# Two pre-normalised graph message-passing layers with residuals and an MLP

A Trainium2 kernel in raw Bass, and a series of changes to it. Each change is traced through the code, then its result is given.

The node features stay in `xres`, and each layer normalises them into `tbl3`, which SP stores chunk by chunk to `table_dram[L]` so that GpSimd can gather source rows by the indices in `stage`. Edges are handled in `ROUNDS` rounds of five sections: ScalarE stages indices and columns, TensorE multiplies gathered rows by one-hot windows, and VectorE adds each window into `agg`. After the first layer TensorE multiplies `agg` by the centred `w0T`, VectorE updates `xres` and normalises it again through `hbuf`. The second layer adds edge-attribute products, applies Relu, sums in the same way and ends in a two-matrix MLP. Counting semaphores such as `chunk_ready`, `chunk_stored`, `idx_staged` and `layer_done` order the engines, and a branch on `far` handles edges outside the windows.

## The inputs

The reference program's inputs, by name, type and shape:

~~~text
x: float32 [12500, 64]
src: int32 [400000]
dst: int32 [400000]
edge_attr_32: float32 [400000, 32]
edge_weight: float32 [400000]
L0_gnn_weight: float32 [64, 64]
L0_gnn_b: float32 [64]
L1_gnn_We: float32 [32, 64]
L1_gnn_be: float32 [64]
L1_gnn_W1: float32 [64, 64]
L1_gnn_b1: float32 [64]
L1_gnn_W2: float32 [64, 64]
L1_gnn_b2: float32 [64]
~~~

## The kernel

This version passes the check below. Parts that the changes do not touch are left out, as marked.

~~~python
import concourse.bass as bass
from concourse import mybir
from contextlib import ExitStack
def gnn_preln_two_layers(nc, x, src, dst, edge_attr, edge_weight, w0, b0, we, be, w1, b1, w2, b2, out):
    fp32, fp16, bf16, i32 = mybir.dt.float32, mybir.dt.float16, mybir.dt.bfloat16, mybir.dt.int32
    ALU = mybir.AluOpType
    ACT = mybir.ActivationFunctionType
    AX = mybir.AxisListType
    N, D = x.shape
    E, ED = edge_attr.shape
    P = 128
    NP = 125
    NC = N // NP
    TILES, SECTIONS = 5, 5
    LOG_W = 5
    WINDOW = 2 ** LOG_W
    TPR = TILES * SECTIONS
    SEC_E = TILES * P
    ROUNDS = E // (TPR * P)
    RE = TPR * P
    NSEC = ROUNDS * SECTIONS
    HI = 392
    HG, HP = 4, 98
    GEN = 500
    NGEN = N // GEN
    FAR = 20000.0
    CH, CHC = 10, NC // 10
    PARTS = 3
    LOOKS = SECTIONS - 1
    LC = NC // LOOKS
    LAST = SECTIONS - 1
    EPS = 1e-5
    EARLY = 3
    MG = 5
    LOADS = 2 + 3 + 2 + 2 + TILES - 1
    GROUP4 = 4
    W_ACT = 23
    assert NP * NC == N and ROUNDS * RE == E and ROUNDS <= P and LC * LOOKS == NC and LC * P * 2 == NC * D and NGEN * GEN == N and HP * HG * WINDOW >= N
    meta_dram = nc.dram_tensor("section_meta", (NSEC + ROUNDS,), i32, kind="Internal").ap()
    deg_dram = nc.dram_tensor("degrees", (HG * HP * WINDOW,), fp32, kind="Internal").ap()
    table_dram = [nc.dram_tensor(f"table{L}", (N, D), fp32, kind="Internal").ap() for L in range(2)]
    ea_view = edge_attr.rearrange("(r s p j) d -> r s p (j d)", s=SECTIONS, p=P, j=TILES)
    ctx = ExitStack()
    with ctx:
        def sb(name, shape, dt=fp32):
            return ctx.enter_context(nc.sbuf_tensor(name, shape, dt))
        def sem(name):
            return ctx.enter_context(nc.semaphore(name))
# ... lines 49 to 91 left out
        PAD = WINDOW // 2
# ... lines 93 to 100 left out
        def ohb_of(s):
            return flat_msg[:, s * (HI + 2):s * (HI + 2) + HI + 1]
# ... lines 103 to 118 left out
        ps = ctx.enter_context(nc.psum_tensor("ps", [P, 8, 512], fp32))
        def tr_bank(s):
            return ps[:, s % 2, :]
        def mbank(s):
            return ps[:, 2 + s % 3, 0:TILES * D]
        def win(s):
            return ps[0:D, 7, s * WINDOW:(s + 1) * WINDOW]
# ... lines 126 to 129 left out
        diag_zeroed = sem("diag_zeroed")
        consts_ready = sem("consts_ready")
        meta_ready, meta_stored, meta_loaded = sem("meta_ready"), sem("meta_stored"), sem("meta_loaded")
        rel_ready, srcf_ready = sem("rel_ready"), sem("srcf_ready")
        edge_tr, edge_ev = sem("edge_tr"), sem("edge_ev")
        hist_ready, degmm_done, degs_ready = sem("hist_ready"), sem("degmm_done"), sem("degs_ready")
        deg_stored, deg_loaded = sem("deg_stored"), sem("deg_loaded")
        agg_zeroed = sem("agg_zeroed")
        flag_ready = sem("flag_ready")
        xc_ready, sq_ready = sem("xc_ready"), sem("sq_ready")
        chunk_ready, chunk_stored = sem("chunk_ready"), sem("chunk_stored")
        var_ready, sd_ready = sem("var_ready"), sem("sd_ready")
        dve_step, act_step, pool_step = sem("dve_step"), sem("act_step"), sem("pool_step")
        idx_staged, pool_turn = sem("idx_staged"), sem("pool_turn")
        gathered = [sem(f"gathered{s}") for s in range(SECTIONS)]
        cols_staged, act_turn = sem("cols_staged"), sem("act_turn")
        onehot_ready, summed, relued = sem("onehot_ready"), sem("summed"), sem("relued")
        agg_done, added = sem("agg_done"), sem("added")
        first_part = sem("first_part")
        id_staged, hot_ready, looked, row_ready = sem("id_staged"), sem("hot_ready"), sem("looked"), sem("row_ready")
        ea_loaded = [sem(f"ea_loaded{s}") for s in range(SECTIONS)]
        ea_tr, ea_ev, ea_prod = sem("ea_tr"), sem("ea_ev"), sem("ea_prod")
        w0_tr, w0_ev = sem("w0_tr"), sem("w0_ev")
        mid_mm, mid_ev = sem("mid_mm"), sem("mid_ev")
        ht_mm, ht_ev = sem("ht_mm"), sem("ht_ev")
        z1_mm, z1_ev, z2_mm, z2_ev = sem("z1_mm"), sem("z1_ev"), sem("z2_mm"), sem("z2_ev")
        out_stored = sem("out_stored")
        gp_dst = sem("gp_dst")
        gp_ready = [sem(f"gp_ready{k}") for k in range(3)]
        gp_oh, gp_mm, gp_add = ([sem(f"{n}{k}") for k in range(3)] for n in ("gp_oh", "gp_mm", "gp_add"))
        gp_idx, gp_got, gp_msg = ([sem(f"{n}{k}") for k in range(2)] for n in ("gp_idx", "gp_got", "gp_msg"))
        gp_ea, gp_tr, gp_ev, gp_prod, gp_sum, gp_relu = (sem(n) for n in ("gp_ea", "gp_tr", "gp_ev", "gp_prod", "gp_sum", "gp_relu"))
        gp_step, layer_done = sem("gp_step"), sem("layer_done")
        iota_copied = sem("iota_copied")
        hist_step, sign_step = sem("hist_step"), sem("sign_step")
        block_ready, blocks_ready, over_ready, w0c_ready = (sem(n) for n in ("block_ready", "blocks_ready", "over_ready", "w0c_ready"))
        gp_row, gp_turn = sem("gp_row"), sem("gp_turn")
        gp_step2 = [sem(f"gp_shift{k}") for k in range(2)]
        def wait(eng, s, n):
            if not isinstance(n, int) or n > 0:
                eng.wait_ge(s, n)
        def linker(eng, s):
            count = [0]
            def link(ins):
                count[0] += 1
                ins.then_inc(s, 1)
                eng.wait_ge(s, count[0])
            return link
        def rounds(eng, body):
            body(0, True, False)
            with eng.Fori(1, ROUNDS - 1) as i:
                body(i, False, False)
            body(ROUNDS - 1, False, True)
        def rows_in(L, s, i):
            tiles = TILES - 1 if s == LAST else TILES
            return i * (16 * tiles) + 16 * (TILES + L * (TILES + (ROUNDS - 1) * tiles))
        def looks(L, i, step):
            return LOOKS * (L * ROUNDS + i) + step
        def look_of(i, s, first, last):
            if s == LAST:
                return None if last else (i + 1, 0)
            return (i, s + 1) if s + 1 < LOOKS and not first else None
        def one(i):
            return bass.ds(i, 1) if not isinstance(i, int) else slice(i, i + 1)
        def edge_rows(a):
            return a.rearrange("(r e) -> r e", e=RE)
        EDGE_T = [(a, k, min(GROUP4, TPR - k)) for a in range(3) for k in range(0, TPR, GROUP4)]
        HT_T = NC // GROUP4
        NMG = NC // MG
        PAIRS = -(-NC // (2 * GROUP4))
        def halves(n):
            return min(2, NC // GROUP4 - 2 * n)
        block = ctx.enter_context(nc.Block())
        @block.sync
        def _(sp):
# ... lines 205 to 207 left out
            sp.dma_start(wgt_e, edge_rows(edge_weight)).then_inc(ld_wgt, 16)
            sp.dma_start(w0_s[:, :], w0).then_inc(ld_par, 16)
            sp.dma_start(w1_s[:, :], w1).then_inc(ld_par, 16)
            for n, b in enumerate((b0, b2, be)):
                sp.dma_start(rows[:, n, :], b.partition_broadcast(NP)).then_inc(ld_par, 16)
            for h in range(2):
                sp.dma_start(b1_c[h * D:(h + 1) * D, :], b1.rearrange("(d o) -> d o", o=1)).then_inc(ld_par, 16)
            sp.wait_ge(diag_zeroed, 1)
            for h in range(2):
                sp.dma_start(w2_s[h * D:(h + 1) * D, h, :], w2).then_inc(ld_par, 16)
            for j in range(TILES - 1):
                sp.dma_start(we_s[j * ED:(j + 1) * ED, j, :], we).then_inc(ld_par, 16)
            sp.wait_ge(meta_ready, 1)
            sp.dma_start(meta_dram[0:NSEC].rearrange("(r s) -> r s", s=SECTIONS), meta_i[:, :]).then_inc(meta_stored, 16)
# ... lines 222 to 227 left out
            def general_dst(k, after, n):
                sp.wait_ge(after, n)
                for s in range(SECTIONS):
                    sp.dma_start(left_i[:, :, s * TILES:(s + 1) * TILES].bitcast(i32),
                                 dst.rearrange("(r s p j) -> s p r j", s=SECTIONS, p=P, j=TILES)[s]).then_inc(gp_dst, 16)
# ... lines 233 to 238 left out
            def store_table(L):
                t = table_dram[L].rearrange("(p c) d -> p c d", c=NC)
                for c in range(CH):
                    sp.wait_ge(chunk_ready, L * CH + c + 1)
                    sp.dma_start(t[:, c * CHC:(c + 1) * CHC, :], tbl3[:, c * CHC:(c + 1) * CHC, :]).then_inc(chunk_stored, 16)
            store_table(0)
            with sp.If(far > 0):
                general_dst(1, agg_done, NSEC)
            store_table(1)
            def load_round(i, first, last):
                for s in range(SECTIONS):
                    if not first:
                        sp.wait_ge(ea_tr, 2 * (i * SECTIONS + s - SECTIONS + 1))
                    sp.dma_start(ea[:, s, :], ea_view[i, s]).then_inc(ea_loaded[s], 16)
# ... lines 253 to 260 left out
            for c in range(CH):
                sp.wait_ge(z2_ev, -(-(c + 1) * CHC // (2 * GROUP4)))
                sp.dma_start(o[:, c * CHC:(c + 1) * CHC, :], xres[:, c * CHC:(c + 1) * CHC, :]).then_inc(out_stored, 16)
            sp.wait_ge(out_stored, 16 * CH)
        @block.gpsimd
        def _(pool):
            link = linker(pool, pool_step)
            link(nc.gpsimd.memset(we_s[:, :, :], 0.0))
            nc.gpsimd.memset(w2_s[:, :, :], 0.0).then_inc(diag_zeroed, 1)
            link(nc.gpsimd.iota(iota_g[:, :], pattern=[[1, GEN]], base=0, channel_multiplier=0,
                                allow_small_or_imprecise_dtypes=True))
# ... lines 272 to 275 left out
            nc.gpsimd.affine_select(out=ident[:, :], in_=ident[:, :], compare_op=ALU.not_equal, fill=1.0, base=0,
                                    pattern=[[-1, P]], channel_multiplier=1).then_inc(consts_ready, 1)
            pool.wait_ge(block_ready, 1)
            for n in range(LOG_W):
                size = float(WINDOW >> (n + 1))
# ... lines 281 to 287 left out
            pool.sem_inc(blocks_ready, 1)
            pool.wait_ge(ld_x, 16)
            half = D // 2
            link(nc.gpsimd.tensor_tensor(tbl3[:, :, 0:half], xres[:, :, 0:half], xres[:, :, half:D], ALU.add))
# ... lines 292 to 295 left out
            for c in range(CH):
                cs = slice(c * CHC, (c + 1) * CHC)
                nc.gpsimd.tensor_tensor(xres[:, cs, :], xres[:, cs, :],
                                        mean[:, cs].unsqueeze(2).to_broadcast([NP, CHC, D]),
                                        ALU.subtract).then_inc(xc_ready, 1)
            for c in range(CH):
                cs = slice(c * CHC, (c + 1) * CHC)
                pool.wait_ge(xc_ready, c + 1)
                nc.gpsimd.tensor_tensor(hbuf[:, cs, :], xres[:, cs, :], xres[:, cs, :], ALU.mult).then_inc(sq_ready, 1)
            pool.wait_ge(edge_ev, len(EDGE_T))
            pool.wait_ge(over_ready, 1)
            pool.wait_ge(rel_ready, 2)
            nc.gpsimd.memset(agg[0:D, :], 0.0).then_inc(agg_zeroed, 1)
            pool.wait_ge(flag_ready, 1)
            far = pool.value_load(flag_i[0:1, 0:1], min_val=0, max_val=1)
            def gather(L, s, j, done):
                nc.gpsimd.indirect_dma_start(
                    out=g[:, s, j, :], out_offset=None, in_=table_dram[L][:, :],
                    in_offset=bass.IndirectOffsetOnAxis(ap=stage[:, s, j:j + 1], axis=0)).then_inc(done, 16)
            for L in range(2):
                pool.wait_ge(chunk_stored, 16 * CH * (L + 1))
                def gather_round(i, first, last):
                    for s in range(SECTIONS):
                        pool.wait_ge(idx_staged, (i + L * ROUNDS) * SECTIONS + s + 1)
                        pool.sem_inc(pool_turn, 1)
                        for j in range(TILES if first or s < LAST else TILES - 1):
                            gather(L, s, j, gathered[s])
                rounds(pool, gather_round)
                with pool.If(far > 0):
                    with pool.Fori(0, ROUNDS) as i:
                        pool.wait_ge(gp_idx[L], i + 1)
                        pool.sem_inc(pool_turn, 1)
                        for k in range(TPR):
                            gather(L, k // TILES, k % TILES, gp_got[L])
        @block.scalar
        def _(act):
            link = linker(act, act_step)
            act.wait_ge(consts_ready, 1)
            act.wait_ge(ld_src, 16)
            nc.scalar.copy(src_e, src_e.bitcast(i32)).then_inc(srcf_ready, 1)
            act.wait_ge(rel_ready, 2)
            link(nc.scalar.activation(hit_act, rel_b[:, :], ACT.Relu, bias=half_off[0:ROUNDS, WINDOW:WINDOW + 1],
                                      accum_out=over[:, :]))
            act.sem_inc(over_ready, 1)
            for s in range(SECTIONS):
                for w in range(W_ACT, WINDOW + 1):
                    n = s * (WINDOW + 1 - W_ACT) + w - W_ACT
                    wait(act, sign_step, n - 1)
                    nc.scalar.activation(hit_act[:, n % 2 * SEC_E:(n % 2 + 1) * SEC_E], rel_b[:, s * SEC_E:(s + 1) * SEC_E],
                                         ACT.Sign, bias=half_off[0:ROUNDS, w:w + 1],
                                         accum_out=signs[:, s, w - W_ACT:w - W_ACT + 1]).then_inc(sign_step, 1)
            for n, (a, k, m) in enumerate(EDGE_T):
                act.wait_ge(edge_tr, n + 1)
                to = (rel, idx, wgt)[a]
                nc.scalar.copy(to[:, :, k:k + m].rearrange("p r k -> p k r"),
                               ps[:, n % 4, 0:m * ROUNDS].rearrange("p (k r) -> p k r", r=ROUNDS)).then_inc(edge_ev, 1)
            act.wait_ge(w0_tr, 1)
            nc.scalar.copy(w0T[:, 0:D], ps[0:D, 7, 0:D]).then_inc(w0_ev, 1)
            def deviations(L):
                def root(c):
                    cs = slice(c * CHC, (c + 1) * CHC)
                    act.wait_ge(var_ready, L * (CH + 1) + c + 1)
                    nc.scalar.activation(rstd[:, cs], rstd[:, cs], ACT.Sqrt).then_inc(sd_ready, 1)
                for c in range(CH):
                    if L == 1:
                        act.wait_ge(xc_ready, CH + c + 1)
                        nc.scalar.activation(hbuf[:, c * CHC:(c + 1) * CHC, :], xres[:, c * CHC:(c + 1) * CHC, :],
                                             ACT.Square).then_inc(sq_ready, 1)
                    if c >= 1:
                        root(c - 1)
                root(CH - 1)
            deviations(0)
            act.wait_ge(flag_ready, 1)
            far = act.value_load(flag_i[0:1, 0:1], min_val=0, max_val=1)
            def stage_section(i, s):
                nc.scalar.copy(stage[:, s:s + 1, :], idx[:, one(i), s * TILES:(s + 1) * TILES]).then_inc(idx_staged, 1)
                nc.scalar.copy(cols[:, s:s + 1, :, :], relw[:, one(i), :, s * TILES:(s + 1) * TILES]).then_inc(cols_staged, 1)
            def stage_id(i):
                nc.scalar.copy(id_col[:, :], idx[:, one(i), TPR - 1:TPR].rearrange("p o k -> p (o k)")).then_inc(id_staged, 1)
            act.wait_ge(edge_ev, len(EDGE_T))
            for s in range(SECTIONS):
                stage_section(0, s)
            act.wait_ge(var_ready, CH + 1)
            nc.scalar.activation(norm[:, :], norm[:, :], ACT.Sqrt).then_inc(sd_ready, 1)
            def stage_round(i, first, last):
                if not last:
                    for s in range(SECTIONS):
                        act.wait_ge(agg_done, i * SECTIONS + s + 1)
                        act.sem_inc(act_turn, 1)
                        stage_section(i + 1, s)
                        if s == 0:
                            stage_id(i + 1)
            def first_parts(L):
                act.wait_ge(chunk_stored, 16 * CH * (L + 1))
                for c in range(CH):
                    cs = slice(c * CHC, (c + 1) * CHC)
                    nc.scalar.copy(planes[:, 0, cs, :], tbl3[:, cs, :]).then_inc(first_part, 1)
            first_parts(0)
            rounds(act, stage_round)
            deviations(1)
            aggc = agg[0:D, 0:N].rearrange("f (p c) -> f c p", c=NC)
            for n in range(HT_T):
                act.wait_ge(ht_mm, n + 1)
                nc.scalar.copy(aggc[:, n * GROUP4:(n + 1) * GROUP4, :],
                               ps[0:D, n % 4, 0:GROUP4 * NP].rearrange("f (c p) -> f c p", p=NP)).then_inc(ht_ev, 1)
            def evacuate(q, s, trd, evd, slot):
                t = tr_bank(s)
                act.wait_ge(trd, 2 * q + 2)
                nc.scalar.copy(eaT[:, slot, 0, :], t[:, 0:P]).then_inc(evd, 1)
                nc.scalar.copy(eaT[0:ED, slot, 1, :], t[0:ED, P:2 * P]).then_inc(evd, 1)
            act.wait_ge(layer_done, 1)
            for s in range(SECTIONS):
                stage_section(0, s)
            evacuate(0, 0, ea_tr, ea_ev, 0)
            first_parts(1)
            def act_round(i, first, last):
                for s in range(SECTIONS):
                    q = i * SECTIONS + s
                    act.wait_ge(summed, q + 1)
                    nc.scalar.activation(msg[:, s, :, :], msg[:, s, :, :], ACT.Relu).then_inc(relued, 1)
                    if not (last and s == SECTIONS - 1):
                        act.wait_ge(ea_prod, q + 1)
                        evacuate(q + 1, (s + 1) % SECTIONS, ea_tr, ea_ev, ((s + 1) % SECTIONS) % 2)
                    if not last:
                        stage_section(i + 1, s)
                        if s == 0:
                            stage_id(i + 1)
            rounds(act, act_round)
            with act.If(far > 0):
                with act.Fori(0, ROUNDS) as i:
                    for s in range(SECTIONS):
                        q = i * SECTIONS + s
                        evacuate(q, s, gp_tr, gp_ev, s % 2)
                        act.wait_ge(gp_sum, q + 1)
                        nc.scalar.activation(msg[:, s, :, :], msg[:, s, :, :], ACT.Relu).then_inc(gp_relu, 1)
            for n in range(PAIRS):
                act.wait_ge(z1_mm, n + 1)
                if n >= 1:
                    act.wait_ge(z2_mm, n)
                h = D * halves(n)
                nc.scalar.activation(r1[0:h, 0:GROUP4 * NP], ps[0:h, n % 2, 0:GROUP4 * NP], ACT.Relu,
                                     bias=b1_c[0:h, 0:1]).then_inc(z1_ev, 1)
        @block.vector
        def _(dve):
            link = linker(dve, dve_step)
            def mul(o, a, b, op=ALU.mult):
                return nc.vector.tensor_tensor(o, a, b, op)
            dve.wait_ge(ld_dst, 16)
            ds3 = dst_e.bitcast(i32).rearrange("r (s e) -> r s e", s=SECTIONS)
            rel3 = rel_e.rearrange("r (s e) -> r s e", s=SECTIONS)
            link(nc.vector.tensor_reduce(lo[:, :], ds3, AX.X, ALU.min))
            mul(rel3, ds3, lo[:, :].unsqueeze(2).to_broadcast([ROUNDS, SECTIONS, SEC_E]), ALU.subtract).then_inc(rel_ready, 1)
            nc.vector.tensor_copy(meta_i[:, :], lo[:, :]).then_inc(meta_ready, 1)
            dve.wait_ge(rel_ready, 1)
# ... lines 450 to 452 left out
            link(nc.vector.tensor_copy(bh[:, :], block_i[:, :]))
            nc.vector.scalar_tensor_tensor(bl[:, :], bh[:, :], -float(WINDOW), lo[:, :], ALU.mult, ALU.add).then_inc(block_ready, 1)
            def variance(L, c):
                cs = slice(c * CHC, (c + 1) * CHC)
                dve.wait_ge(sq_ready, L * CH + c + 1)
                link(nc.vector.tensor_reduce(rstd[:, cs], hbuf[:, cs, :], AX.X, ALU.add))
                nc.vector.tensor_scalar(rstd[:, cs], rstd[:, cs], 1.0 / D, EPS, ALU.mult, ALU.add).then_inc(var_ready, 1)
            link(nc.vector.memset(hist[:, :, :], 0.0))
            dve.wait_ge(rel_ready, 2)
# ... lines 462 to 491 left out
            def far_edges(k):
                dve.wait_ge(gp_dst, 16 * SECTIONS * (k + 1))
                nc.vector.tensor_copy(left, left_i.bitcast(i32)).then_inc(gp_ready[k], 1)
                dve.wait_ge(gp_ready[k], 1)
                nc.vector.tensor_scalar(left, left, FAR, None, ALU.subtract).then_inc(gp_ready[k], 1)
                nc.vector.tensor_scalar(left_i, rel[:, :, :], float(WINDOW), None, ALU.is_ge).then_inc(gp_ready[k], 1)
                dve.wait_ge(gp_ready[k], 3)
                mul(left, left, left_i).then_inc(gp_ready[k], 1)
                dve.wait_ge(gp_ready[k], 4)
                nc.vector.tensor_scalar(left, left, FAR, None, ALU.add).then_inc(gp_ready[k], 1)
                dve.wait_ge(gp_ready[k], 5)
            with dve.If(far > 0):
# ... lines 504 to 510 left out
                dve.wait_ge(gp_ready[0], 8)
                nc.vector.scalar_tensor_tensor(left, left_i, -float(WINDOW), left, ALU.mult, ALU.add).then_inc(gp_ready[0], 1)
                dve.wait_ge(gp_ready[0], 9)
                with dve.Fori(0, ROUNDS) as i:
# ... lines 515 to 517 left out
                    for k in range(TPR):
# ... lines 519 to 524 left out
                        mul(degs[:, :, :].rearrange("h g l -> h (g l)"), degs[:, :, :].rearrange("h g l -> h (g l)"),
                            ps[0:HP, 4, 0:HG * WINDOW], ALU.add).then_inc(gp_add[0], 1)
                        dve.wait_ge(gp_add[0], n + 1)
            dve.sem_inc(degs_ready, 1)
            for c in range(EARLY, CH):
                variance(0, c)
            dve.wait_ge(ld_par, 16 * LOADS)
            link(nc.vector.tensor_reduce(b0_mean[:, :], rows[:, 0, :], AX.X, ALU.add))
            link(nc.vector.tensor_scalar(b0_mean[:, :], b0_mean[:, :], 1.0 / D, None, ALU.mult))
            link(nc.vector.tensor_scalar(rows[:, 0, :], rows[:, 0, :], b0_mean[:, 0:1], None, ALU.subtract))
            link(nc.vector.tensor_scalar(mean[:, :], mean[:, :], b0_mean[:, 0:1], None, ALU.add))
            dve.wait_ge(w0_ev, 1)
            link(nc.vector.tensor_reduce(w0T[:, D:D + 1], w0T[:, 0:D], AX.X, ALU.add))
            link(nc.vector.tensor_scalar(w0T[:, D:D + 1], w0T[:, D:D + 1], 1.0 / D, None, ALU.mult))
            nc.vector.tensor_scalar(w0T[:, 0:D], w0T[:, 0:D], w0T[:, D:D + 1], None, ALU.subtract).then_inc(w0c_ready, 1)
            dve.wait_ge(sd_ready, CH)
            link(nc.vector.reciprocal(rstd[:, :], rstd[:, :]))
            dve.wait_ge(deg_loaded, 16)
            nc.vector.tensor_scalar(norm[:, :], deg[:, :], 1.0, None, ALU.max).then_inc(var_ready, 1)
            dve.wait_ge(sd_ready, CH + 1)
            link(nc.vector.reciprocal(norm[:, :], norm[:, :]))
            link(nc.vector.tensor_scalar(deg[:, :], deg[:, :], 0.0, None, ALU.is_gt))
            link(mul(norm[:, :], norm[:, :], deg[:, :]))
            link(mul(rstd[:, :], rstd[:, :], norm[:, :]))
            def normed_rows(c, to):
                cs = slice(c * CHC, (c + 1) * CHC)
                return nc.vector.scalar_tensor_tensor(to[:, cs, :], xres[:, cs, :], 0.0,
                                                      rstd[:, cs].unsqueeze(2).to_broadcast([NP, CHC, D]),
                                                      ALU.max, ALU.mult)
            for c in range(CH):
                normed_rows(c, tbl3).then_inc(chunk_ready, 1)
            nc.vector.tensor_copy(iota_p, iota_g[:, 0:WINDOW]).then_inc(iota_copied, 1)
            dve.wait_ge(iota_copied, 1)
            dve.wait_ge(agg_zeroed, 1)
            def layer(L):
                if L == 0:
                    dve.wait_ge(chunk_ready, CH)
                    link(mul(xres[:, :, :], xres[:, :, :], rows[:, 0, :].unsqueeze(1).to_broadcast([NP, NC, D]), ALU.add))
                else:
                    dve.wait_ge(chunk_ready, 2 * CH)
                    link(mul(xres[:, :, :], xres[:, :, :], mean[:, :].unsqueeze(2).to_broadcast([NP, NC, D]), ALU.add))
                    link(mul(xres[:, :, :], xres[:, :, :], rows[:, 1, :].unsqueeze(1).to_broadcast([NP, NC, D]), ALU.add))
                    dve.wait_ge(ht_ev, HT_T)
                def split(c):
                    cs = slice(c * CHC, (c + 1) * CHC)
                    r = msg[0:NP, :, :, :].rearrange("p s j d -> p (s j) d")[:, 0:CHC, :]
                    dve.wait_ge(first_part, L * CH + c + 1)
                    link(mul(r, tbl3[:, cs, :], planes[:, 0, cs, :], ALU.subtract))
                    link(nc.vector.tensor_copy(planes[:, 1, cs, :], r))
                    link(mul(planes[:, 2, cs, :], r, planes[:, 1, cs, :], ALU.subtract))
                dve.wait_ge(chunk_stored, 16 * CH * (L + 1))
                def dve_round(i, first, last):
                    if first:
                        dve.sem_inc(hot_ready, LOOKS)
                    for s in range(SECTIONS):
                        q = i * SECTIONS + s
                        Q = q + L * NSEC
                        base = dve.value_load(meta_row[0:1, one(q)],
# ... lines 583 to 589 left out
                        if not first and s == LAST:
                            dve.wait_ge(looked, 2 + looks(L, i + 1, 0))
                            nc.vector.tensor_reduce(g[:, LAST, TILES - 1, :], rows_p.rearrange("p (t d) -> p d t", d=D),
                                                    AX.X, ALU.add).then_inc(row_ready, 1)
                        if L == 1:
                            dve.wait_ge(gathered[s], rows_in(1, s, i))
# ... lines 596 to 598 left out
                            mul(msg[:, s, :, :], mbank(s).rearrange("p (j d) -> p j d", d=D), g[:, s, :, :],
                                ALU.add).then_inc(summed, 1)
                        look = look_of(i, s, first, last)
                        if look:
# ... lines 603 to 609 left out
                        a = agg[0:D, bass.ds(base, WINDOW)]
                        mul(a, a, win(s), ALU.add).then_inc(added, 1)
                        if first:
                            for c in range(s * CH // SECTIONS, (s + 1) * CH // SECTIONS):
# ... lines 614 to 616 left out
                with dve.If(far > 0):
                    far_edges(L + 1)
                    with dve.Fori(0, ROUNDS) as i:
# ... lines 620 to 627 left out
                        else:
                            for s in range(SECTIONS):
                                dve.wait_ge(gp_prod, i * SECTIONS + s + 1)
                                mul(msg[:, s, :, :], mbank(s).rearrange("p (j d) -> p j d", d=D), g[:, s, :, :],
                                    ALU.add).then_inc(gp_sum, 1)
                        with dve.Fori(0, NGEN) as v:
                            for k in range(TPR):
                                n = (i * NGEN + v) * TPR + k
                                if k == 0:
                                    dve.wait_ge(gp_step2[L], i * (NGEN + 1) + v + 1)
                                nc.vector.tensor_scalar(wide[:, :], iota_g[:, :], shift[:, k:k + 1], None,
                                                        ALU.is_equal).then_inc(gp_oh[L + 1], 1)
                                dve.wait_ge(gp_mm[L + 1], n + 1)
                            nc.vector.tensor_scalar(shift[:, :], shift[:, :], float(GEN), None, ALU.subtract).then_inc(gp_step2[L], 1)
                            a = agg[0:D, bass.ds(v * GEN, GEN)]
                            mul(a, a, ps[0:D, 7, 0:GEN], ALU.add).then_inc(gp_add[L + 1], 1)
                            dve.wait_ge(gp_add[L + 1], i * NGEN + v + 1)
                dve.sem_inc(layer_done, 1)
            layer(0)
            def finish(c):
                cs = slice(c * CHC, (c + 1) * CHC)
                dve.wait_ge(sd_ready, CH + 1 + c + 1)
                link(nc.vector.reciprocal(rstd[:, cs], rstd[:, cs]))
                link(normed_rows(c, hbuf))
                mul(tbl3[:, cs, :], hbuf[:, cs, :], rows[:, 2, :].unsqueeze(1).to_broadcast([NP, CHC, D]),
                    ALU.add).then_inc(chunk_ready, 1)
            for n in range(NMG):
                cs = slice(n * MG, (n + 1) * MG)
                p = ps[0:NP, n % 4, 0:MG * (D + 1)].rearrange("p (c d) -> p c d", d=D + 1)
                c = (n + 1) * MG // CHC - 1
                dve.wait_ge(mid_mm, n + 1)
                mul(scratch[:, n % 2, :, :], p, norm[:, cs].unsqueeze(2).to_broadcast([NP, MG, D + 1])).then_inc(mid_ev, 1)
                dve.wait_ge(mid_ev, n + 1)
                mul(mean[:, cs], mean[:, cs], scratch[:, n % 2, :, D:D + 1].rearrange("p c o -> p (c o)"), ALU.add)
                last = mul(xres[:, cs, :], xres[:, cs, :], scratch[:, n % 2, :, 0:D], ALU.add)
                if (n + 1) * MG % CHC == 0:
                    last.then_inc(xc_ready, 1)
                    if c >= 1:
                        variance(1, c - 1)
                    if c >= 2:
                        finish(c - 2)
            finish(CH - 2)
            variance(1, CH - 1)
            finish(CH - 1)
            layer(1)
            for n in range(PAIRS):
# ... lines 674 to 677 left out
                mul(a, a, ps[0:NP, 2 + n % 2, 0:GROUP4 * h * D].rearrange("p (c h d) -> p h c d", h=h, d=D),
                    ALU.add).then_inc(z2_ev, 1)
        @block.tensor
        def _(pe):
            pe.wait_ge(consts_ready, 1)
            pe.wait_ge(ld_par, 16 * LOADS)
            nc.tensor.transpose(ps[0:D, 7, 0:D], w0_s[:, :], ident[0:D, 0:D]).then_inc(w0_tr, 1)
            for n, (a, k, m) in enumerate(EDGE_T):
# ... lines 686 to 720 left out
            def transposes(s, done):
                t = tr_bank(s)
                cut = (TILES - 1) * ED
                nc.tensor.transpose(t[:, 0:P], ea[:, s, 0:cut], ident[:, :]).then_inc(done, 1)
                nc.tensor.transpose(t[0:ED, P:2 * P], ea[:, s, cut:cut + ED], ident[:, :]).then_inc(done, 1)
            def products(s, done):
                nc.tensor.matmul(mbank(s)[:, 0:(TILES - 1) * D], eaT[:, s % 2, 0, :],
                                 we_s[:, :, :].rearrange("p j d -> p (j d)"), start=True, stop=True)
                last = nc.tensor.matmul(mbank(s)[:, (TILES - 1) * D:], eaT[0:ED, s % 2, 1, :], we_s[0:ED, 0, :],
                                        start=True, stop=True)
                last.then_inc(done, 1)
            def window_sums(rows_of, s):
                for j in range(TILES):
                    last = nc.tensor.matmul(win(s), rows_of[:, s, j, :], oh[:, s, j, :], start=(j == 0), stop=(j == TILES - 1))
                last.then_inc(agg_done, 1)
            def turn_attributes(s, i):
                pe.wait_ge(ea_loaded[s], 16 * (i + 1))
                transposes(s, ea_tr)
            def use_attributes(q, s):
                pe.wait_ge(ea_ev, 2 * (q + 1))
                products(s, ea_prod)
            def look_up(L, i, step):
                pe.wait_ge(hot_ready, looks(L, i, step) + 1)
                for c in range(LC):
                    last = nc.tensor.matmul(rows_p, hot[:, step % 2, c, :], planes[:, 0:PARTS, step * LC + c, :],
                                            start=(step == 0 and c == 0), stop=(step == LOOKS - 1 and c == LC - 1))
                last.then_inc(looked, 1)
            pe.sem_inc(looked, 2)
            for L in range(2):
# ... lines 750 to 778 left out
                with pe.If(far > 0):
                    with pe.Fori(0, ROUNDS) as i:
# ... lines 781 to 789 left out
                                pe.wait_ge(gp_relu, i * SECTIONS + s + 1)
                        pe.sem_inc(gp_turn, 1)
                        with pe.Fori(0, NGEN) as v:
                            for k in range(TPR):
                                pe.wait_ge(gp_oh[L + 1], (i * NGEN + v) * TPR + k + 1)
                                nc.tensor.matmul(ps[0:D, 7, 0:GEN], msg[:, k // TILES, k % TILES, :], wide[:, :],
                                                 start=(k == 0), stop=(k == TPR - 1)).then_inc(gp_mm[L + 1], 1)
                pe.wait_ge(layer_done, L + 1)
                aggc = agg[0:D, 0:N].rearrange("f (p c) -> f c p", c=NC)
                if L == 0:
                    pe.wait_ge(w0c_ready, 1)
                    for n in range(NMG):
                        if n >= 4:
                            pe.wait_ge(mid_ev, n - 3)
                        for c in range(MG):
                            last = nc.tensor.matmul(ps[0:NP, n % 4, c * (D + 1):(c + 1) * (D + 1)],
                                                    aggc[:, n * MG + c, :], w0T[:, :], start=True, stop=True)
                        last.then_inc(mid_mm, 1)
                    pe.wait_ge(chunk_ready, 2 * CH)
                    for n in range(HT_T):
                        if n >= 4:
                            pe.wait_ge(ht_ev, n - 3)
                        for c in range(GROUP4):
                            last = nc.tensor.transpose(ps[0:D, n % 4, c * NP:(c + 1) * NP], hbuf[:, n * GROUP4 + c, :],
                                                       ident[0:NP, 0:NP])
                        last.then_inc(ht_mm, 1)
                    pe.wait_ge(ht_ev, HT_T)
                else:
                    def first_product(n):
                        if n >= 2:
                            pe.wait_ge(z1_ev, n - 1)
                        for h in range(halves(n)):
                            k = (2 * n + h) * GROUP4
                            last = nc.tensor.matmul(ps[h * D:(h + 1) * D, n % 2, 0:GROUP4 * NP], w1_s[:, :],
                                                    aggc[:, k:k + GROUP4, :], start=True, stop=True)
                        last.then_inc(z1_mm, 1)
                    first_product(0)
# ... lines 827 to 838 left out
_INS = ['x', 'src', 'dst', 'edge_attr_32', 'edge_weight', 'L0_gnn_weight', 'L0_gnn_b', 'L1_gnn_We', 'L1_gnn_be',
        'L1_gnn_W1', 'L1_gnn_b1', 'L1_gnn_W2', 'L1_gnn_b2']
def kernel(**inputs):
# ... lines 842 to 847 left out
    for name in _INS:
        a = _np.ascontiguousarray(inputs[name])
        arrays[f"in_{name}_dram"] = a
        args.append(nc.dram_tensor(f"in_{name}_dram", a.shape, _mybir.dt.from_np(a.dtype), kind="ExternalInput").ap())
    out = nc.dram_tensor("out_0_dram", inputs['x'].shape, _mybir.dt.float32, kind="ExternalOutput").ap()
# ... lines 853 to 856 left out
~~~

## The check

Each version is built for the chip and then run in the instruction-level simulator with its race detector on. The run must end, and the outputs must be finite and agree with the reference within bounds. A version can fail by a data race (a PSUM bank conflict among them), a semaphore race, a deadlock, NaN or inf, wrong values, a read of memory that it has not written, or a refusal by the build. The simulator fills memory that was never written with NaN and refuses most reads of bytes that still belong to an earlier tile.

## Change 1, to the kernel above

This one passes the check and is taken as given; a later change starts from it.

~~~diff
--- before.py
+++ after.py
@@ -145,7 +145,7 @@
         cols_staged, act_turn = sem("cols_staged"), sem("act_turn")
         onehot_ready, summed, relued = sem("onehot_ready"), sem("summed"), sem("relued")
         agg_done, added = sem("agg_done"), sem("added")
-        first_part = sem("first_part")
+        first_part, own_ready = sem("first_part"), sem("own_ready")
         id_staged, hot_ready, looked, row_ready = sem("id_staged"), sem("hot_ready"), sem("looked"), sem("row_ready")
         ea_loaded = [sem(f"ea_loaded{s}") for s in range(SECTIONS)]
         ea_tr, ea_ev, ea_prod = sem("ea_tr"), sem("ea_ev"), sem("ea_prod")
~~~

## Change 2, on top of change 1

~~~diff
--- before.py
+++ after.py
@@ -313,6 +313,14 @@
                     out=g[:, s, j, :], out_offset=None, in_=table_dram[L][:, :],
                     in_offset=bass.IndirectOffsetOnAxis(ap=stage[:, s, j:j + 1], axis=0)).then_inc(done, 16)
             for L in range(2):
+                if L == 1:
+                    pool.wait_ge(ld_par, 16 * LOADS)
+                    for c in range(CH):
+                        cs = slice(c * CHC, (c + 1) * CHC)
+                        pool.wait_ge(own_ready, c + 1)
+                        nc.gpsimd.tensor_tensor(tbl3[:, cs, :], hbuf[:, cs, :],
+                                                rows[:, 2, :].unsqueeze(1).to_broadcast([NP, CHC, D]),
+                                                ALU.add).then_inc(chunk_ready, 1)
                 pool.wait_ge(chunk_stored, 16 * CH * (L + 1))
                 def gather_round(i, first, last):
                     for s in range(SECTIONS):
@@ -561,7 +569,7 @@
                     dve.wait_ge(chunk_ready, CH)
                     link(mul(xres[:, :, :], xres[:, :, :], rows[:, 0, :].unsqueeze(1).to_broadcast([NP, NC, D]), ALU.add))
                 else:
-                    dve.wait_ge(chunk_ready, 2 * CH)
+                    dve.wait_ge(own_ready, CH)
                     link(mul(xres[:, :, :], xres[:, :, :], mean[:, :].unsqueeze(2).to_broadcast([NP, NC, D]), ALU.add))
                     link(mul(xres[:, :, :], xres[:, :, :], rows[:, 1, :].unsqueeze(1).to_broadcast([NP, NC, D]), ALU.add))
                     dve.wait_ge(ht_ev, HT_T)
@@ -648,9 +656,7 @@
                 cs = slice(c * CHC, (c + 1) * CHC)
                 dve.wait_ge(sd_ready, CH + 1 + c + 1)
                 link(nc.vector.reciprocal(rstd[:, cs], rstd[:, cs]))
-                link(normed_rows(c, hbuf))
-                mul(tbl3[:, cs, :], hbuf[:, cs, :], rows[:, 2, :].unsqueeze(1).to_broadcast([NP, CHC, D]),
-                    ALU.add).then_inc(chunk_ready, 1)
+                normed_rows(c, hbuf).then_inc(own_ready, 1)
             for n in range(NMG):
                 cs = slice(n * MG, (n + 1) * MG)
                 p = ps[0:NP, n % 4, 0:MG * (D + 1)].rearrange("p (c d) -> p c d", d=D + 1)
@@ -805,7 +811,7 @@
                             last = nc.tensor.matmul(ps[0:NP, n % 4, c * (D + 1):(c + 1) * (D + 1)],
                                                     aggc[:, n * MG + c, :], w0T[:, :], start=True, stop=True)
                         last.then_inc(mid_mm, 1)
-                    pe.wait_ge(chunk_ready, 2 * CH)
+                    pe.wait_ge(own_ready, CH)
                     for n in range(HT_T):
                         if n >= 4:
                             pe.wait_ge(ht_ev, n - 3)
~~~

The change moves the second layer's `tbl3` addition from the Vector engine's `finish` to GpSimd, with `own_ready` marking each `hbuf` chunk and replacing two `chunk_ready` waits. Two things are to be checked: whether GpSimd overwrites `tbl3` only after every first-layer reader has finished, and whether everything after the `own_ready` wait in `layer(1)` is ordered against GpSimd's reads of `hbuf` and writes of `tbl3`.

First-layer `tbl3` is read by the stores of `store_table(0)`, by ScalarE in `first_parts(0)` and by VectorE in `split`. GpSimd itself waits for `chunk_stored` at 16 * 10 = 160, all ten stores, before gathering. `split(c)` waits for `first_part` at `c + 1`, raised by ScalarE's finished copy, and wraps its own `tbl3` read in `link`, so VectorE moves on only when both have finished, and `finish` comes after `layer(0)`. `finish(c)` also waits for `sd_ready` from `deviations(1)`, behind `first_parts(0)` on ScalarE's queue, strict FIFO by the Trainium skill (PSUM — Partial Sum Buffer). `own_ready` at `c + 1` thus follows all three readers.

Past `dve.wait_ge(own_ready, CH)` VectorE updates `xres`, which GpSimd's addition does not touch, and all ten `normed_rows(c, hbuf)` reads of `xres` are over. It then waits for `chunk_stored` at 320. SP stores chunk c only at `chunk_ready` 10 + c + 1, the last ten raised by GpSimd's finished additions, so the second-layer rounds follow every GpSimd access; `first_parts(1)` waits for the same 320. TensorE's transposes only read `hbuf`. GpSimd needs `ld_par` at 16 * 13 and ten `own_ready`, both raised before `layer(1)`, so no circle forms.

Verdict: it passes the check.

Result: the version passed the check.

## Change 3, on top of change 2

~~~diff
--- before.py
+++ after.py
@@ -569,7 +569,7 @@
                     dve.wait_ge(chunk_ready, CH)
                     link(mul(xres[:, :, :], xres[:, :, :], rows[:, 0, :].unsqueeze(1).to_broadcast([NP, NC, D]), ALU.add))
                 else:
-                    dve.wait_ge(own_ready, CH)
+                    dve.wait_ge(chunk_ready, 2 * CH)
                     link(mul(xres[:, :, :], xres[:, :, :], mean[:, :].unsqueeze(2).to_broadcast([NP, NC, D]), ALU.add))
                     link(mul(xres[:, :, :], xres[:, :, :], rows[:, 1, :].unsqueeze(1).to_broadcast([NP, NC, D]), ALU.add))
                     dve.wait_ge(ht_ev, HT_T)
~~~

The change makes the Vector engine in `layer(1)` wait for `chunk_ready` at `2 * CH` instead of `own_ready` at `CH`. Two things are to be checked: whether GpSimd can issue all its second-layer `chunk_ready` increments without anything the Vector engine does after this wait, and whether that wait also orders the `xres` updates after the `normed_rows(c, hbuf)` reads of `xres`.

GpSimd's block under `if L == 1:` waits for `ld_par` at 16 * 13 = 208 and for `own_ready` at 1 to 10. The 13 parameter loads are issued by SP before any table store, and the ten `own_ready` increments come from `finish(0)` to `finish(9)`, all called before `layer(1)`. Ahead of that block, `gather_round` needs `idx_staged` up to `NSEC`; ScalarE supplies 5 + 5 * (`ROUNDS` - 1) = `NSEC` before `deviations(1)`, on which `finish` depends. None of these waits needs an instruction that VectorE issues after the changed line, so `chunk_ready` reaches 20.

`chunk_ready` receives ten increments from `normed_rows(c, tbl3)` and ten from GpSimd's additions. Addition c is issued behind `pool.wait_ge(own_ready, c + 1)`, and `own_ready` rises when `normed_rows(c, hbuf)` completes, its read of `xres` included. A count of 20 therefore contains all ten `own_ready` increments, so the `mean` and `rows[:, 1, :]` additions into `xres` follow those reads. TensorE still waits for `own_ready`, so the transposes that feed `ht_ev` proceed without VectorE passing the changed wait.

Verdict: it passes the check.

Result: the version passed the check.

## Change 4, to the kernel above

~~~diff
--- before.py
+++ after.py
@@ -393,6 +393,9 @@
             first_parts(0)
             rounds(act, stage_round)
             deviations(1)
+            act.wait_ge(layer_done, 1)
+            for s in range(SECTIONS):
+                stage_section(0, s)
             aggc = agg[0:D, 0:N].rearrange("f (p c) -> f c p", c=NC)
             for n in range(HT_T):
                 act.wait_ge(ht_mm, n + 1)
~~~

The change makes the Scalar engine wait for `layer_done` and run `stage_section(0, s)` for all sections before the `ht_mm` copies, keeping the later identical staging. Two things are to be checked: whether the counts of `idx_staged` and `cols_staged` still match what their waiters expect in the second layer, and whether no reader of `stage` or `cols` can overlap the repeated writes.

In the first layer ScalarE stages five sections up front and five in each of `ROUNDS` - 1 rounds, so `idx_staged` stands at `NSEC`. GpSimd's second-layer gather for section 0 of round 0 waits for `(i + L * ROUNDS) * SECTIONS + s + 1`, which is `NSEC` + 1. The added loop supplies `NSEC` + 1 to `NSEC` + 5 before the `ht_mm` copies, and the kept loop raises five more. Both counters then stand five higher than in the kernel above, and the `idx_staged` waits of GpSimd are unchanged.

With that gate open, GpSimd needs only `chunk_stored` at 320 to start reading `stage[:, 0, 0:1]` for a gather that raises `gathered[0]`. Meanwhile ScalarE performs the `ht_mm` copies and reaches the kept `stage_section(0, 0)`, which writes `stage[:, 0:1, :]`. Its `layer_done` wait speaks only of the first layer; nothing orders it after the second-layer gather. The write races that read.

This write recopies the same `idx` slice. The surplus is a second, harmful fault, met later: round 1's section 0 needs `NSEC` + 6, which the kept loop's first copy supplies while `stage` holds round 0's indices.

Verdict: it fails with a data race.

Result: the version failed with a data race.

~~~text
RaceCondition: Single-core race (core 0)
WRITE(stage) without proper synchronization with prior op READ(stage) that updates gathered0 to 10016, but this WRITE only waited on gathered0 >= 10000.
Prior Instruction I-760 :  PL DMACopy out=[dt.float32@g_set:[[1600, 128], [1, 64]]] in=[dt.float32@table1_set:[[64, 12500], [1, 64]], dt.int32@stage_set:[[25, 128], [1, 1]], R[Pool_last_index_758]] queue=qPoolDynamic mode=Copy oob_is_err=True cce_op=AluOpType.bypass single_packet=False ant_dge_precooked=False  update:S[gathered0]+=16
Current Instruction I-1551 : ACT TensorCopy wait:S[layer_done]>=1 out=[dt.int32@stage_set:[[25, 128], [1, 5]]] in=[dt.float32@idx_set:[[3125, 128], [1, 5]]]  update:S[idx_staged]++1
~~~
